# A change to a kernel

A Trainium2 kernel in raw Bass. Each change is traced through the code before it is run; then its result is given, and at the end why.

## The inputs

From the reference program:

~~~python
kernel_name = 'mk_decoder_preln_d1_seqx_r8_393b5d'
~~~

The reference program's inputs, by name, type and shape:

~~~text
x: float32 [16, 128, 256]
ctx_512: float32 [16, 128, 64]
L0_attn_Wq: float32 [256, 2048]
L0_attn_Wk: float32 [256, 512]
L0_attn_Wv: float32 [256, 512]
L0_attn_Wo: float32 [2048, 256]
L0_attn_lam: float32 [16]
L0_xattn_Wq: float32 [2048, 256]
L0_xattn_w_kc_q: float32 [16, 128, 192]
L0_xattn_w_kc_kv: float32 [16, 128, 64]
L0_xattn_W_qr: float32 [16, 192, 64]
L0_xattn_W_kr: float32 [16, 64, 64]
L0_xattn_Wo: float32 [256, 2048]
L0_ffn_gate_w: float32 [16, 256]
L0_ffn_w1: float32 [16, 352, 256]
L0_ffn_w2: float32 [16, 256, 176]
L0_ffn_shared_w1: float32 [704, 256]
L0_ffn_shared_w2: float32 [256, 352]
~~~

## The kernel

This version passes the check below. Parts that the changes do not touch are left out, as marked.

~~~python
import concourse.bass as bass
from concourse import mybir
from contextlib import ExitStack
B, S, DM = 16, 128, 256
KT = DM // 128
CB = 4
NC = B // CB
CW = CB * S
H, HG = 16, 4
NG = H // HG
UN = B
WINDOW = 64
QH = S // 2
SW = HG * S * 3 // 4
# ... lines 15 to 17 left out
XQ, XC = 192, 64
XT = HG * XQ // 128
XP = HG // 2
E, EI, SI, TOPK = 16, 176, 352, 6
# ... lines 22 to 25 left out
RB_QR = RB_KCQ + HG * XQ
# ... lines 27 to 50 left out
def expert_rows(tile):
    at, end = 128 * tile, 128 * tile + 128
    while at < end:
        e = at // EI
        to = min(end, EI * (e + 1))
        yield e, at - 128 * tile, to - 128 * tile
        at = to
def spread_dmas(g):
    return sum(len(list(expert_rows(c_tile(g, t)))) for t in range(SH_N if g == 0 else 0, TG))
def wait(eng, sem, value):
    if isinstance(value, int) and value <= 0:
        return
    eng.wait_ge(sem, value)
def decoder_kernel(nc, x, ctx_in, in_wqk, in_wv, in_wo, in_lam, in_taba, in_rawb, in_tabb, in_kvtab,
# ... lines 65 to 68 left out
    def sem(name):
        return ctx.enter_context(nc.semaphore(name))
    def sb(stack, name, shape, dt=f32):
        return stack.enter_context(nc.sbuf_tensor(name, shape, dt))
    with ctx:
# ... lines 74 to 84 left out
        idb = sb(ctx, "idb", [128, 128], bf16)
        maskf = sb(ctx, "maskf", [128, 128])
        maskb = sb(ctx, "maskb", [128, SW], bf16)
# ... lines 88 to 105 left out
        taba = sb(am, "taba", [128, 6, S])
        ktmp = sb(am, "ktmp", [128, 2, CW])
# ... lines 108 to 112 left out
        qab = sb(am, "qab", [128, 2, 2, HG, CW])
        ea = sb(am, "ea", [128, 2, 2, HG * S])[:, :, :, 0:SW]
        kva = sb(am, "kva", [128, 2, 3, CW])
# ... lines 116 to 168 left out
        ps = ctx.enter_context(nc.psum_tensor("ps", [128, 8, 512], f32))
        def bank(n):
            return ps[:, n, :]
        def quads(ap):
            return ap.rearrange("p (h k) -> p h k", k=S)
# ... lines 174 to 178 left out
        ln_tp, ln_f = sem("ln_transposed"), sem("ln_feature_major")
        ln_h, ln_l, ln_l2 = sem("ln_high"), sem("ln_low_first_tile"), sem("ln_low_second_tile")
        a_raw, a_tab = sem("a_raw_loaded"), sem("a_tables_loaded")
        a_wvl, a_wld = sem("a_wv_loaded"), sem("a_weights_loaded")
# ... lines 183 to 189 stand in the diff
        a_df, a_re, a_dd = sem("a_difference"), sem("a_clipped"), sem("a_denominator")
        a_cb, a_dn = sem("a_norm_ready"), sem("a_weights_normed")
        a_tp, a_pt, a_pv = sem("a_transposed"), sem("a_pt_ready"), sem("a_pv")
        a_woh, a_wol, a_ol = sem("a_wo_high"), sem("a_wo_low"), sem("a_o_low")
# ... lines 194 to 210 left out
        c_cd, c_cw = sem("c_comb_stored"), [sem("c_comb_spread_even"), sem("c_comb_spread_odd")]
        c_sg, c_hs, c_h = sem("c_silu"), sem("c_silu_comb"), sem("c_hidden_ready")
        c_hr, c_l = sem("c_hidden_high"), sem("c_hidden_low")
# ... lines 214 to 222 stand in the diff
                   ("final", 12, 0): [("prep", 0)], ("final", 12, 1): [("prep", 1)],
                   ("final", 13, 0): [("prep", 2)], ("final", 13, 1): [("prep", 3)], ("final", 13, 2): [("prep", 4)],
                   ("final", 14, 0): [("prep", 5)], ("final", 14, 1): [("ln", 5, 0)], ("final", 14, 2): [("ln", 5, 1)],
# ... lines 226 to 240 left out
        def bcast(tab):
            return tab.unsqueeze(1).broadcast_to([128, CB, S])
# ... lines 243 to 256 left out
        def b_split(ap, h):
            first, at = b_rows(h)
            return [ap[:, first:first + 2, :, at:at + 64],
                    ap[:, 4 + first // 2, :, at:at + 64].rearrange("p k (j a) -> p j k a", j=2)]
# ... lines 261 to 265 left out
        def b_slot(u, s, final=False):
# ... lines 267 to 293 left out
        A_S, B_S = [ps[:, 0:2, :], ps[:, 2:4, :]], ps[:, 0:2, 0:XP * S].rearrange("q i (p k) -> q i p k", k=S)
        def early(ap):
            return ap[..., 0:XP * QH].rearrange("... (p k) -> ... p k", k=QH)
        def late(ap):
            return ap[..., XP * QH:SW].rearrange("... (p k) -> ... p k", k=S)
        def a_blocks(ap):
            return [early(ap)[..., p, :] for p in range(XP)] + [late(ap)[..., p, :] for p in range(XP)]
        def by_head(ap):
            return ap.rearrange("p h (b q) -> p b h q", b=2)
        def by_block(ap):
            return ap.rearrange("p (b h q) -> p b h q", b=2, q=QH)
        PTB, OB, YB, PJ, QRB = 4, 5, 6, 7, 7
        C_G, C_U, C_X = [2, 3], [4, 5], [6, 7]
        def ln_bank(c, kt):
            return 2 * (c % 2) + kt
        def ex_before(g, c, t):
            if c < 0:
                g, c = g - 1, c + NC
            if isinstance(g, int) and g <= 0:
# ... lines 313 to 320 left out
        def _(sp):
            for c in range(NC):
# ... lines 323 to 328 left out
                if c == 1:
                    sp.dma_start(taba[:, :, :], in_taba).then_inc(a_tab, 16)
                    for at in (0, QH):
                        sp.dma_start(maskf[at:at + QH, 0:QH], mask[0:QH, 0:QH]).then_inc(s_mask, 16)
                        sp.dma_start(masku[at:at + QH, :], mask[QH:S, :]).then_inc(s_mask, 16)
                    sp.dma_start(wv[:, :, :], in_wv).then_inc(a_wvl, 16)
            sp.dma_start(nlam[:, :], in_lam).then_inc(a_wld, 16)
            sp.dma_start(wo[:, :, :], in_wo).then_inc(a_wld, 16)
            for g in range(NG):
                if g < NG - 1:
# ... lines 339 to 348 stand in the diff
            sp.wait_ge(a_vf, NG * NC)
            sp.wait_ge(a_pf, NG * NC * AW)
            sp.wait_ge(a_k, NG * NC)
            sp.dma_start(kvin[:, :, :], ctx_in.rearrange("b p d -> p b d")).then_inc(b_ctx, 16)
            sp.dma_start(kvtab[:, :, :], in_kvtab).then_inc(b_ctx, 16)
            for at in (0, 64):
                sp.dma_start(tabb[at:at + 64, 0, :, :], in_tabb[0:64, 0]).then_inc(b_ctx, 16)
                sp.dma_start(tabb[at:at + 32, 1, :, :], in_tabb[96:128, 0]).then_inc(b_ctx, 16)
                sp.dma_start(tabb[at + 32:at + 64, 1, :, :], in_tabb[0:32, 1]).then_inc(b_ctx, 16)
                sp.dma_start(tabb[at:at + 32, 2, :, :], in_tabb[64:96, 0]).then_inc(b_ctx, 16)
                sp.dma_start(tabb[at + 32:at + 64, 2, :, :], in_tabb[32:64, 1]).then_inc(b_ctx, 16)
            sp.wait_ge(s_cst2, 2)
            sp.dma_start(gw[:, :, 0:E], in_gate).then_inc(c_gws, 16)
            def cross(taken):
                sp.wait_ge(b_if, taken + 1)
                for at in range(0, 128, 32):
                    to = at + 32 if at % 64 == 0 else at - 32
                    sp.dma_start(qsw[to:to + 32, :, :], qcs[at:at + 32, 0:2, 1, :]).then_inc(b_sw, 16)
# ... lines 367 to 383 left out
            def store_comb(r):
                sp.wait_ge(c_cc, 1)
                for j in range(CB):
                    at = CW * r + S * j
                    sp.dma_start(comb_d[:, at:at + S], combt[E * j:E * (j + 1), r, :]).then_inc(c_cd, 16)
            def spread(g, c):
# ... lines 390 to 393 left out
                wait(sp, c_hs, 0 if (g, c) == (0, 0) else ex_before(g, c - 1, 0))
# ... lines 395 to 414 left out
        def _(pe):
# ... lines 416 to 448 left out
            def a_project(g_to, c, item, fresh, turns=1):
                if turns > 1:
                    wait(pe, a_pf, item + 1 - turns)
                elif item == AV + 1:
                    pe.wait_ge(a_vf, (g_to * NC + c) + 1)
                elif item == 0 and AV == AN - 1:
                    pe.wait_ge(a_vf, g_to * NC + c)
                else:
                    wait(pe, a_pf, (g_to * NC + c) * AW + a_tile(item))
                to = PJ - (item % turns if turns > 1 else 0)
                if item == AV:
                    for j in range(CB):
                        tok = slice(S * (CB * c + j), S * (CB * c + j + 1))
                        for kt in range(KT):
                            last = pe.matmul(quads(bank(to))[:, j, :], xnf[:, kt, tok],
                                             wv[:, kt, bass.ds(g_to * 128, 128)], start=kt == 0, stop=kt == KT - 1)
                else:
                    if fresh:
                        pe.wait_ge(a_lo, g_to * AW + (a_tile(item) + 1))
                    t = slice(128 * a_tile(item), 128 * a_tile(item) + 128)
                    last = three_pass(bank(to), lambda kt: wah[:, kt, t], lambda kt: wal[:, kt, t], c)
                last.then_inc(a_pj, 1)
            def a_unit(g, u, first=False, final=False, drain=False):
                n, c, j = g * UN + u, u // CB, u % CB
                def slot(s):
                    if not drain and (j, s) in A_SLOT and not (final and c == NC - 1):
# ... lines 475 to 477 left out
                        if first and not ahead and A_SLOT[j, s] == 0:
                            ln_ready(c + 1)
                        a_project(g + 1 if ahead else g, (c + 1) % NC, A_SLOT[j, s], ahead)
                    for what in A_EXTRA.get((a_part(first, final, drain), u, s), []):
# ... lines 482 to 489 left out
                        else:
                            ahead = [i for k, i in A_SLOT.items() if k <= (j, s)]
                            if final and c == NC - 1:
                                ahead = []
                            pe.wait_ge(a_pf, (g * NC + (c + 1)) * AW + len([i for i in ahead if i != AV]))
# ... lines 495 to 504 left out
                    for kt in range(KT):
                        ln_turn(2, kt, OB + kt)
                if not drain:
# ... lines 508 to 527 stand in the diff
                    pe.wait_ge(a_dn, n - 1)
                    wait(pe, a_pt, n - 2)
                    if first and u == 2:
                        pe.wait_ge(ln_h, 2 * 2 + KT)
                    if first and u == 2:
                        pe.wait_ge(a_ptz, 1)
                    for p in range(XP):
                        pe.transpose(quads(bank(PTB))[0:QH, p, :], early(ea[:, u % 2, 0, :])[:, p, :], idf[:, :])
                    for p in range(XP):
                        last = pe.transpose(quads(bank(PTB))[:, XP + p, :], late(ea[:, u % 2, 0, :])[:, p, :], idf[:, :])
                    last.then_inc(a_tp, 1)
                slot(1)
                if two:
                    w = (u - 2) % UN
                    pe.wait_ge(a_pt, n - 1)
                    wait(pe, a_ol, n - 2)
                    pe.matmul(bank(OB), quads(kva[:, (w // CB) % 2, 2, :])[:, w % CB, :],
                              pt[:, u % 2, :, :], start=True, stop=True).then_inc(a_pv, 1)
                if not (first and u < 3):
# ... lines 547 to 549 left out
                    wait(pe, a_y, n - 3)
                    for h in range(HG):
                        for i, (o_, w_) in enumerate(((oah, woh), (oah, wol), (oal, woh))):
                            last = pe.matmul(ps[:, YB, 0:DM], o_[:, (u - 3) % 2, h, :], w_[:, h, :],
                                             start=h == 0 and i == 0, stop=h == HG - 1 and i == 2)
                    last.then_inc(a_wo, 1)
                slot(2)
            def b_prep(g_to, t, bk):
                pe.wait_ge(b_raw_s, g_to * 16 + 16)
                if t < HG:
# ... lines 560 to 564 left out
                for k in range(XT // 2):
                    for h, a, w, row in b_segments(XT // 2 * (t - HG) + k):
                        p, i = h // 2, h % 2
                        at = RB_QR + 2 * p * 2 * XQ + XQ * i + a
                        last = pe.matmul(bk[row:row + w, 128 * k:128 * (k + 1)], raw_b[:, at:at + w],
                                         raw_b[:, RB_KR + 128 * p:RB_KR + 128 * (p + 1)], start=True, stop=True)
                return last
            def b_contract(g_to, c, n, steps):
                q = g_to * NC + c
                pe.wait_ge(b_rp, XT // 2 * q + (1 if steps[0] == 0 else 3))
                if steps[0] == 0:
                    wait(pe, b_if, n - 1)
                    wait(pe, b_qs, q)
# ... lines 578 to 587 left out
            def b_do(g_to, c, what, n):
                kind, t = what
                bk = bank(2 + n_par(n))
                wait(pe, b_if, n - 1)
                if kind == "prep":
                    b_prep(g_to, t, bk).then_inc(b_it, 1)
                    return
                if kind == "qr":
                    b_contract(g_to, c, n, (1, 2)).then_inc(b_it, 1)
                    return
                if kind == "qb":
                    if c == 0:
                        pe.wait_ge(b_if, prep_of(g_to, t) + 1)
# ... lines 601 to 616 left out
            def b_unit(g, u, first=False, final=False, drain=False):
                n, c, j = g * UN + u, u // CB, u % CB
                def slot(s):
# ... lines 620 to 638 left out
                    for what in b_slot(u, s, final):
                        ahead = c == NC - 1 or what[0] == "prep"
                        g_to = g + 1 if ahead and what[0] != "wco" else g
# ... lines 642 to 644 left out
                if not drain:
# ... lines 646 to 648 left out
                    wait(pe, b_ex, n)
                    for p in range(XP):
                        for i in range(2):
                            for q in range(2):
                                d, at = slice(64 * i, 64 * i + 64), S * j + 64 * q
# ... lines 654 to 657 left out
                if two:
                    pe.wait_ge(b_dn, n - 1)
                    wait(pe, b_pt, n - 2)
# ... lines 661 to 664 left out
                if not (first and u < 3):
# ... lines 666 to 668 left out
                    wait(pe, b_y, n - 3)
# ... lines 670 to 674 left out
                if two:
                    w = (u - 2) % UN
                    pe.wait_ge(b_pt, n - 1)
                    wait(pe, b_ol, n - 2)
# ... lines 679 to 687 left out
            def c_gate(g, k, c, t):
# ... lines 689 to 691 left out
                if isinstance(g, int) and g == 0 and t == 0:
                    ln_ready(2 * NC + c)
                wait(pe, c_sg, v - 1)
                three_pass(bank(C_G[k % 2]), lambda kt: wch[:, t, 128 * kt:128 * (kt + 1)],
                           lambda kt: wcl[:, t, 128 * kt:128 * (kt + 1)], c).then_inc(c_g, 1)
            def c_up(g, k, c, t):
                v = g * (NC * TG) + k
                wait(pe, c_h, v - 1)
                three_pass(bank(C_U[k % 2]), lambda kt: wch[:, t, 256 + 128 * kt:384 + 128 * kt],
                           lambda kt: wcl[:, t, 256 + 128 * kt:384 + 128 * kt], c).then_inc(c_u, 1)
            def c_logits():
                pe.wait_ge(c_gws, 16)
                pe.wait_ge(ln_h, 3 * NC * KT)
                for kt in range(KT):
                    for c in range(NC):
                        last = pe.matmul(ps[EQ * c:EQ * (c + 1), C_X[0], :], gw[:, kt, :], xnf[:, kt, CW * c:CW * (c + 1)],
                                         start=kt == 0, stop=kt == KT - 1, skip_group_check=True)
                last.then_inc(c_lg, 1)
            def c_token_major():
                pe.wait_ge(c_lt, 1)
                for j in range(CB):
                    last = pe.transpose(quads(bank(C_X[1]))[:, j, :], glt[:, S * j:S * (j + 1)], idf[:, :])
# ... lines 714 to 721 left out
            for c in range(len(A_START)):
# ... lines 723 to 725 left out
                    ln_ready(0)
                for item in A_START[c]:
                    if item == AV:
                        pe.wait_ge(a_wvl, 16)
                    a_project(0, 0, item, True, A_TURNS)
            pe.wait_ge(a_vf, 1)
            pe.wait_ge(s_cst, 3)
            pe.wait_ge(a_wld, 32)
            for u in range(UN):
                a_unit(0, u, first=True)
            for g in range(1, NG - 1):
                for u in range(UN):
# ... lines 738 to 760 left out
            def c_down(v, par, g, c, t):
                pe.wait_ge(c_l, v + 1)
                begin, end = c_ends(g, c, t)
                if begin:
                    wait(pe, c_y, c_runs(g, c, t))
                for j in range(CB):
                    for i, (h_, w_) in enumerate(((hhh, wch), (hhh, wcl), (hhl, wch))):
                        last = pe.matmul(ps[:, j // 2, DM * (j % 2):DM * (j % 2 + 1)],
                                         h_[:, par, S * j:S * (j + 1)], w_[:, t, 2 * KT * 128:RC_T],
                                         start=begin and j % 2 == 0 and i == 0, stop=end and i == 2,
                                         skip_group_check=True)
                last.then_inc(c_dn, 1)
            def c_unit(g, k, c, t, before):
                v = g * (NC * TG) + k
                first = isinstance(g, int) and g == 0
# ... lines 776 to 805 left out
        def _(dve):
            def ln_stats(m):
# ... lines 808 to 821 left out
                dve.tensor_scalar(veps[:, CB * c:CB * (c + 1)], mv[:, CB * c:CB * (c + 1), 1], LN_EPS, None,
                                  ALU.add).then_inc(ln_var, 1)
            def ln_norm(m):
                c = m % NC
                dve.wait_ge(ln_rs, m + 1)
                wait(dve, ln_tp, 2 * (m - 2) + 2)
                for j in range(CB):
                    b = CB * c + j
                    last = dve.tensor_scalar(xnt[:, c % 2, j, :], x_sb[:, b, :], mv[:, b, 0:1], rstd[:, b:b + 1],
                                             ALU.subtract, ALU.mult)
                last.then_inc(ln_xt, 1)
            def ln_low(m):
                tok = slice(CW * (m % NC), CW * (m % NC + 1))
# ... lines 835 to 846 left out
            def a_take(g_to, c, item, turns=1):
                chunk = g_to * NC + c
                if item == AV:
                    return
# ... lines 851 to 857 stand in the diff
                                                 taba[at:at + 64, 3, :].unsqueeze(1).broadcast_to([64, CB, S]),
                                                 ALU.mult)
# ... lines 860 to 868 stand in the diff
                if i == 0:
                    dve.wait_ge(b_ctx, 16 * 12)
                    for d in (0, half):
                        dve.tensor_tensor(kvt[:, :, d:d + half], kvin[:, :, half - d:XC - d],
                                          kvtab[:, 1, d:d + half].unsqueeze(1).broadcast_to([128, B, half]),
                                          ALU.mult).then_inc(b_kv, 1)
                elif i == 1:
                    dve.wait_ge(a_pv, NG * UN - CB)
                    dve.tensor_tensor(kvr[:, :, 0, :], kvin[:, :, :],
                                      kvtab[:, 0, :].unsqueeze(1).broadcast_to([128, B, XC]), ALU.mult).then_inc(b_kv, 1)
                else:
                    dve.wait_ge(b_kv, 3)
                    dve.tensor_tensor(kvr[:, :, 0, :], kvr[:, :, 0, :], kvt[:, :, :], ALU.add).then_inc(b_kv, 1)
# ... lines 882 to 886 left out
            def a_ratio(n, par):
                dve.wait_ge(a_r2, n + 1)
                dve.tensor_tensor(ratio[:, par, :], rec2[:, par, :], sums[:, par, 0:4], ALU.mult).then_inc(a_rt, 1)
            def a_rho(n, par, g):
                dve.wait_ge(a_rt, n + 1)
                dve.tensor_tensor(rho[:, par, :], ratio[:, par, :], nlams[:, bass.ds(g * HG, HG)], ALU.mult)\
                   .then_inc(a_rh, 1)
            def a_diff(n, par):
                dve.wait_ge(a_rh, n + 1)
                for h, (e0, e1) in enumerate(zip(a_blocks(ea[:, par, 0, :]), a_blocks(ea[:, par, 1, :]))):
                    last = dve.scalar_tensor_tensor(out=e0, in0=e1, scalar=rho[:, par, h:h + 1], in1=e0,
                                                    op0=ALU.mult, op1=ALU.add)
                last.then_inc(a_df, 1)
            def a_den(n, par):
                dve.wait_ge(a_re, n + 1)
                dve.scalar_tensor_tensor(out=den[:, par, :], in0=sums[:, par, 0:4], scalar=DIFF_EPS,
                                         in1=rsum[:, par, :], op0=ALU.mult, op1=ALU.add).then_inc(a_dd, 1)
# ... lines 904 to 906 left out
            def add_x(b, done, n, added):
                dve.wait_ge(done, n + 1)
                dve.tensor_tensor(x_sb[:, b, :], ps[:, YB, 0:DM], x_sb[:, b, :], ALU.add).then_inc(added, 1)
            def a_unit(g, u, first=False, final=False, drain=False):
# ... lines 911 to 913 left out
                def slot(s):
                    if not drain and (j, s) in A_SLOT and not (final and c == NC - 1):
# ... lines 916 to 932 left out
                if not (first and u < 3) and not (drain and u >= 3):
                    dve.wait_ge(a_o, n - 2)
                    wait(dve, a_wo, n - 4)
# ... lines 936 to 939 left out
                if not drain:
                    dve.wait_ge(a_sc, n + 1)
                    wait(dve, a_ex, n - 1)
# ... lines 943 to 1004 left out
            def b_unit(g, u, first=False, final=False, drain=False):
                n = g * UN + u
                def slot(s):
                    if drain:
                        return
                    for what in b_slot(u, s, final):
                        to = ("qr", (u // CB + 1) % 2) if what[0] == "qr" else what
# ... lines 1012 to 1014 left out
                if not (first and u < 3) and not (drain and u >= 3):
                    dve.wait_ge(b_o, n - 2)
                    wait(dve, b_wo, n - 4)
# ... lines 1018 to 1020 left out
                if not drain:
                    dve.wait_ge(b_sc, n + 1)
                    wait(dve, b_ex, n - 1)
                    dve.tensor_reduce(negmax[:, u % 2, 0:HG].rearrange("q (i p) -> q i p", i=2), B_S, axis=AX.X,
                                      op=ALU.max, negate=True).then_inc(b_mx, 1)
                if not (first and u < 1) and not (drain and u >= 1):
                    par = (u - 1) % 2
                    dve.wait_ge(b_ex, n)
                    wait(dve, b_dn, n - 2)
                    dve.reciprocal(rsum[:, par, :], sums[:, par, 0:HG]).then_inc(b_rs, 1)
# ... lines 1031 to 1065 left out
            def gate_take():
                dve.wait_ge(c_lm, 1)
                src = ps[:, C_X[1], :].rearrange("p (j c e) -> p c j e", j=CB, c=NC)[:, :, :, 0:E]
                step(dve.tensor_copy(gl[:, :, :].rearrange("p (c j) e -> p c j e", j=CB), src))
            def gate(i):
                flat = "p b e -> p (b e)"
                def over_e(ap):
                    return ap.unsqueeze(2).broadcast_to([128, B, E])
                thr = g8[:, :, TOPK - 1:TOPK].broadcast_to([128, B, E])
                if i == 0:
                    step(dve.tensor_reduce(gmx[:, :], gl[:, :, :], axis=AX.X, op=ALU.max, negate=True))
                    step(dve.tensor_tensor(gl[:, :, :], gl[:, :, :], over_e(gmx[:, :]), ALU.add))
                elif i == 1:
                    dve.wait_ge(c_ge, 1)
                    step(dve.tensor_reduce(gsum[:, :], ge[:, :, :], axis=AX.X, op=ALU.add))
                    step(dve.reciprocal(grec[:, :], gsum[:, :]))
                    step(dve.tensor_tensor(gp[:, :, :], ge[:, :, :], over_e(grec[:, :]), ALU.mult))
# ... lines 1083 to 1085 left out
                else:
                    step(dve.tensor_tensor(ggt[:, :, :], gp[:, :, :], thr, ALU.is_gt))
                    step(dve.tensor_tensor(geq[:, :, :], gp[:, :, :], thr, ALU.is_equal))
                    step(dve.tensor_reduce(gn[:, :], ggt[:, :, :], axis=AX.X, op=ALU.add))
                    step(dve.tensor_scalar(glim[:, :], gn[:, :], -1.0, float(TOPK), ALU.mult, ALU.add))
                    step(dve.tensor_tensor_scan(gcum[:, :, :].rearrange(flat), gone[:, :, :].rearrange(flat),
                                                geq[:, :, :].rearrange(flat), 0.0, ALU.mult, ALU.add))
                    step(dve.tensor_tensor(gcum[:, :, :], gcum[:, :, :], over_e(glim[:, :]), ALU.is_le))
                    step(dve.tensor_tensor(gcum[:, :, :], gcum[:, :, :], geq[:, :, :], ALU.mult))
                    step(dve.tensor_tensor(gcum[:, :, :], gcum[:, :, :], ggt[:, :, :], ALU.add))
                    step(dve.tensor_tensor(gp[:, :, :], gp[:, :, :], gcum[:, :, :], ALU.mult))
# ... lines 1097 to 1101 left out
            dve.wait_ge(a_tab, 16)
            ln_norm(1)
            dve.wait_ge(s_const, 16)
            dve.wait_ge(s_mask, 64)
            dve.tensor_copy(idb[:, :], idf[:, :]).then_inc(s_cst, 1)
# ... lines 1107 to 1113 stand in the diff
                a_take(0, 0, item, turns=A_TURNS)
            ln_low(1)
            for item in A_START[1]:
                a_take(0, 0, item, turns=A_TURNS)
            dve.wait_ge(a_pf, AW)
            dve.memset(quads(bank(PTB))[QH:S, 0:XP, :], 0.0).then_inc(a_ptz, 1)
            ln_stats(2)
            dve.wait_ge(a_wld, 32)
            for i in range(2):
                rows = slice(QH * i, QH * i + QH)
                of_head = nlam[rows, :].rearrange("r (g p i) -> r g p i", p=XP, i=2)[:, :, :, i]
                dve.tensor_scalar(nlams[rows, :].rearrange("r (g b p) -> r g b p", b=2, p=XP),
                                  of_head.unsqueeze(2).broadcast_to([QH, NG, 2, XP]), -1.0, None, ALU.mult)\
# ... lines 1127 to 1153 left out
            def c_add(v, c, added):
                dve.wait_ge(c_dn, v + 1)
                for i in range(2):
                    dst = x_sb[:, CB * c + 2 * i:CB * c + 2 * i + 2, :].rearrange("p b d -> p (b d)")
                    last = dve.tensor_tensor(dst, bank(i), dst, ALU.add)
                last.then_inc(c_y, 1)
            def c_unit(g, k, c, t):
# ... lines 1161 to 1166 left out
                dve.tensor_tensor(hh[:, par, :], bank(C_U[par]), sg[:, par, :], ALU.mult).then_inc(c_h, 1)
# ... lines 1168 to 1187 left out
        def _(act):
            def copy(dst, src):
                return act.activation(dst, src, ACT.Copy)
            def ln_take(m, kt, bk):
                tok = slice(CW * (m % NC), CW * (m % NC + 1))
# ... lines 1193 to 1199 left out
            def a_high(g_to, tile):
                act.wait_ge(a_raw, g_to * 16 + 16)
                copy(a_split_tile(wah, tile), a_raw_tile(tile)).then_inc(a_hi, 1)
            def a_take_v(g_to, c, turns=1):
                act.wait_ge(a_pj, (g_to * NC + c) * AN + (AV + 1))
                copy(quads(kva[:, c % 2, 2, :]), quads(bank(PJ - AV % turns))).then_inc(a_vf, 1)
            def exps(n, u, maps, mx, ex, free, dst):
                par = u % 2
                act.wait_ge(mx, n + 1)
                wait(act, free, n - 1)
                for m in range(maps):
                    for h in range(HG):
                        i = m * HG + h
                        src = a_blocks(A_S[par][:, m, :])[h] if maps == 2 else B_S[:, h // XP, h % XP, :]
                        last = act.activation(dst(m, h), src, ACT.Exp, bias=negmax[:, par, i:i + 1],
                                              accum_out=sums[:, par, i:i + 1])
                last.then_inc(ex, 1)
            def a_unit(g, u, first=False, final=False, drain=False):
                n, c, j = g * UN + u, u // CB, u % CB
                def slot(s):
                    item = A_SLOT.get((j, s))
# ... lines 1221 to 1227 left out
                    for what in A_EXTRA.get((a_part(first, final, drain), u, s), []):
                        if what[0] == "ln":
                            ln_take(what[1], what[2], PJ)
                        elif what[0] == "prep":
                            b_take(0, 0, what, what[1], None, bank(PJ))
                        elif what[0] == "kt2":
# ... lines 1234 to 1240 stand in the diff
                        act.wait_ge(a_wld, 32)
                    wait(act, a_wo, n - 3)
                    copy(woh[:, :, :], wo[:, bass.ds(g * HG, HG), :]).then_inc(a_woh, 1)
                slot(0)
                two = not (first and u < 2) and not (drain and u >= 2)
                if two:
                    act.wait_ge(a_tp, n - 1)
                    wait(act, a_pv, n - 3)
                    copy(pt[:, u % 2, :, :], quads(bank(PTB))).then_inc(a_pt, 1)
                if not (first and u < 1) and not (drain and u >= 1):
                    act.wait_ge(a_df, n)
                    par = (u - 1) % 2
                    wait(act, a_dd, n - 2)
# ... lines 1254 to 1259 left out
                if two:
                    act.wait_ge(a_pv, n - 1)
                    wait(act, a_wo, n - 3)
                    copy(by_head(oah[:, (u - 2) % 2, :, :]), by_block(bank(OB))).then_inc(a_o, 1)
                if not drain and not (final and u >= UN - 2):
                    act.wait_ge(a_ex, n + 1)
                    copy(A_S[u % 2][:, :, 0:SW], maskb[:, :].unsqueeze(1).broadcast_to([128, 2, SW])).then_inc(a_mk, 1)
# ... lines 1267 to 1270 left out
            def b_take(g_to, c, what, n, par, bk=None):
# ... lines 1272 to 1275 left out
                elif kind == "prep" and t < HG:
# ... lines 1277 to 1279 left out
                    for high, src in zip(b_split(wbh, t), b_columns(bk)):
                        last = copy(high, src)
# ... lines 1282 to 1285 left out
            def b_unit(g, u, first=False, final=False, drain=False):
# ... lines 1287 to 1301 left out
                if two:
                    act.wait_ge(b_tp, n - 1)
                    wait(act, b_pv, n - 3)
                    copy(pt[:, u % 2, :, :], quads(bank(PTB))).then_inc(b_pt, 1)
# ... lines 1306 to 1308 left out
                if two:
                    act.wait_ge(b_pv, n - 1)
                    wait(act, b_wo, n - 3)
# ... lines 1312 to 1315 left out
            def c_high(g_to, t):
                act.wait_ge(c_raw_s, g_to * 16 + 32)
# ... lines 1318 to 1354 left out
            def c_unit(g, k, c, t, final=False):
# ... lines 1356 to 1358 left out
                wait(act, c_h, v - 1)
                act.activation(sg[:, par, :], bank(C_G[par]), ACT.Silu).then_inc(c_sg, 1)
                act.wait_ge(c_h, v + 1)
                wait(act, c_dn, v - 1)
# ... lines 1363 to 1390 left out
        def _(pool):
            def ln_rstd(m):
                cs = slice(CB * (m % NC), CB * (m % NC + 1))
                pool.wait_ge(ln_var, m + 1)
                pool.tensor_tensor(rstd[:, cs], veps[:, cs], mhalf[:, cs], ALU.pow).then_inc(ln_rs, 1)
            def ln_low(m):
                tok = slice(CW * (m % NC), CW * (m % NC + 1))
# ... lines 1398 to 1404 left out
                    ln_low(m)
            def a_low(g_to, tile):
                pool.wait_ge(a_hi, g_to * AW + (tile + 1))
                pool.tensor_tensor(a_split_tile(wal, tile), a_raw_tile(tile), a_split_tile(wah, tile).bitcast(f32),
# ... lines 1409 to 1415 stand in the diff
                    last = pool.tensor_tensor(part, part, rden[:, par, XP * i:XP * (i + 1)].unsqueeze(2)
                                              .broadcast_to([128, XP, (QH, S)[i]]), ALU.mult)
                last.then_inc(a_dn, 1)
            def norm(n, par, ready, done, src, rec):
                pool.wait_ge(ready, n + 1)
                pool.tensor_tensor(src[:, par, :, :], src[:, par, :, :],
                                   rec[:, par, :].unsqueeze(2).broadcast_to([128, HG, S]), ALU.mult).then_inc(done, 1)
            def a_unit(g, u, first=False, final=False, drain=False):
# ... lines 1424 to 1435 left out
                    ln_rstd(5)
                if final and u == 15:
                    ln_low(5)
                if drain and u == 0:
# ... lines 1440 to 1451 stand in the diff
                        if item != AV:
                            a_low(g + 1, a_tile(item))
            def c_low(g_to, t):
                pool.wait_ge(c_hi, g_to * TG + (t + 1))
# ... lines 1456 to 1462 left out
            a_low(0, 1)
            ln_rstd(1)
            ln_low(0)
            for tile in range(2, AW):
# ... lines 1467 to 1472 stand in the diff
                a_unit(0, u, first=True)
            with pool.Fori(1, NG - 1) as g:
                for u in range(UN):
                    a_unit(g, u)
            for u in range(UN):
                a_unit(NG - 1, u, final=True)
            def rope(g_to, c, j, item):
                pool.wait_ge(b_if, item + 1)
                f, s = b_at(2 * j), b_at(2 * j + 1)
                pool.tensor_tensor(qcs[:, f, 0, :], qcs[:, f, 0, :], qcs[:, s, 1, :], ALU.add)
                pool.tensor_tensor(qcs[:, s, 0, :], qcs[:, s, 0, :], qcs[:, f, 1, :], ALU.add).then_inc(b_rp, 1)
            def tails(g_to, c):
                pool.wait_ge(b_sw, 64 * (g_to * NC + (c + 1)))
                pool.tensor_tensor(qcs[:, 0:2, 0, :], qcs[:, 0:2, 0, :], qsw[:, :, :], ALU.add).then_inc(b_rp, 1)
# ... lines 1487 to 1536 left out
            def c_scale(g, c, t):
# ... lines 1538 to 1542 left out
                pool.tensor_tensor(sg[:, par, :], sg[:, par, :], cw[:, c % 2, t, :], ALU.mult).then_inc(c_hs, 1)
# ... lines 1544 to 1557 left out
def _tables(np):
    f = np.float32
    pos = np.arange(S, dtype=f)
    def table(dim, rep):
        inv = (f(1.0) / np.power(f(10000.0), np.arange(0, dim, 2, dtype=f) / f(dim))).astype(f)
        ang = (pos[:, None] * inv[None, :]).astype(f).astype(np.float64)
        cos, sin = np.cos(ang), np.sin(ang)
        if rep:
            return np.repeat(cos, 2, axis=1), np.repeat(sin, 2, axis=1)
# ... lines 1567 to 1573 stand in the diff
    b_tab = np.stack([np.tile(cq, (2, 1)).reshape(3, 128, S), np.tile(sq, (2, 1)).reshape(3, 128, S)])
    b_tab = b_tab.transpose(2, 1, 0, 3)
    ck, sk = table(XC, True)
    sk = np.concatenate([-sk[:, :XC // 2], sk[:, XC // 2:]], axis=1)
    kv = np.stack([ck, sk], axis=1)
    q, k = np.arange(S)[:, None], np.arange(S)[None, :]
    mask = np.where((k <= q) & (k >= q - WINDOW + 1), 0.0, NEG)
    sel = np.zeros((CG + 1, 128, TG, 128))
    for g in range(CG + 1):
        for t in range(TG):
            for i in range(128):
                e = ((g % CG) * TG + t) * 128 + i
                rows = [e // EI + E * m for m in range(3)] if e < E * EI else [3 * E]
                sel[g, rows, t, i] = 1.0
    to = lambda a: np.ascontiguousarray(a.astype(f))
    return to(a_tab), to(b_tab), to(kv), to(mask), to(np.eye(128)), sel.astype(f)
def kernel(**inputs):
    import numpy as np
    import concourse.bacc as _bacc
    from concourse.bass_utils import run_bass_kernel_spmd as _run
    w = {k: np.asarray(v) for k, v in inputs.items()}
    a_tab, b_tab, kvtab, mask, ident, sel = _tables(np)
    f = np.float32
    def rows(a):
        return a.reshape(KT, 128, -1).transpose(1, 0, 2)
    def again(a):
        return np.concatenate([a, a[:1]], axis=0)
    wq, wk, wv = w["L0_attn_Wq"], w["L0_attn_Wk"], w["L0_attn_Wv"]
    a_wqk = []
    for g in range(NG):
        k = wk[:, 128 * g:128 * (g + 1)]
        a_wqk.append(rows(np.concatenate([k[:, :64], k[:, :64], k[:, 64:], k[:, 64:],
                                          wq[:, 512 * g:512 * (g + 1)]], axis=1)))
    a_wv = rows(wv)
    a_wo = w["L0_attn_Wo"].reshape(H, 128, DM).transpose(1, 0, 2)
    a_lam = np.broadcast_to(w["L0_attn_lam"][None, :], (128, H))
# ... lines 1610 to 1613 left out
    b_raw = np.zeros((NG, 128, RB_N), f)
    for g in range(NG):
        for i in range(HG):
# ... lines 1617 to 1653 left out
~~~

## The check

Each version is built for the chip and then run in the instruction-level simulator with its race detector on. The run must end, and the outputs must be finite and agree with the reference within bounds. A version can fail by a data race, a semaphore race, a deadlock, NaN or inf, wrong values, a read of memory that it has not written, or a refusal by the build. The simulator fills memory that was never written with NaN and refuses most reads of bytes that still belong to an earlier tile.

## Change 1, to the kernel above

~~~diff
--- before.py
+++ after.py
@@ -183,7 +183,7 @@
         a_hi, a_lo = sem("a_w_high"), sem("a_w_low")
         a_vf = sem("a_values_taken")
         a_pj, a_pf, a_k = sem("a_projected"), sem("a_projection_taken"), sem("a_k_ready")
-        a_kd, a_tn = sem("a_k_copied"), sem("a_table_negated")
+        a_qx, a_qr, a_tn = sem("a_q_sines_crossed"), sem("a_q_rotated"), sem("a_table_negated")
         a_sc, a_mx, a_ex = sem("a_scores"), sem("a_negmax"), sem("a_exp")
         a_mk = sem("a_mask_in_place")
         a_r2, a_rt, a_rh = sem("a_rec2"), sem("a_ratio"), sem("a_rho")
@@ -214,9 +214,9 @@
         c_dn, c_y = sem("c_down_done"), sem("c_x_added")
         s_out, s_cst2, c_gws = sem("out_stored"), sem("mhalf_ready"), sem("c_gate_weights_loaded")
         block = ctx.enter_context(nc.Block())
-        A_ITEMS = ["k", "q0", "q1", "q2", "v", "q3"]
+        A_ITEMS = ["k", "q0", "q1", "q2", "q3", "v"]
         AN, AV = len(A_ITEMS), A_ITEMS.index("v")
-        A_SLOT = {(0, 1): 0, (1, 0): 1, (1, 1): 2, (2, 1): 3, (3, 0): 4, (3, 1): 5}
+        A_SLOT = {(0, 0): 0, (0, 1): 1, (1, 0): 2, (1, 1): 3, (2, 0): 4, (3, 0): 5}
         AW = AN - 1
         A_EXTRA = {("first", 3, 0): [("ln", 3, 0)], ("first", 7, 0): [("ln", 3, 1)],
                    ("final", 11, 0): [("ln", 4, 0)], ("final", 11, 1): [("ln", 4, 1)],
@@ -339,10 +339,11 @@
                     sp.wait_ge(a_lo, g * AW + AW)
                     sp.dma_start(raw_a[:, :, :], in_wqk[g + 1]).then_inc(a_raw, 16)
                 for c in range(NC):
-                    sp.wait_ge(a_k, g * NC + c + 1)
-                    for m in range(2):
-                        for at in (0, 64):
-                            sp.dma_start(kva[at:at + 64, c % 2, m, :], ktmp[64 * m:64 * m + 64, 0, :]).then_inc(a_kd, 16)
+                    for h in range(HG if g or c else 0):
+                        sp.wait_ge(a_pf, (g * NC + c) * AW + (h + 2))
+                        for to, at in ((64, 0), (0, 64)):
+                            sp.dma_start(qab[to:to + 64, 1 - c % 2, 1, h, :], qab[at:at + 64, c % 2, 1, h, :])\
+                              .then_inc(a_qx, 16)
             sp.wait_ge(a_woh, NG)
             sp.wait_ge(a_wol, NG)
             sp.dma_start(raw_b[:, :], in_rawb[0]).then_inc(b_raw_s, 16)
@@ -508,20 +509,21 @@
                     if j == 0:
                         pe.wait_ge(a_pf, (g * NC + (c + 1)) * AW)
                         pe.wait_ge(a_vf, g * NC + (c + 1))
-                        pe.wait_ge(a_kd, 64 * (g * NC + (c + 1)))
+                        pe.wait_ge(a_k, g * NC + (c + 1))
+                        pe.wait_ge(a_qr, HG * (g * NC + (c + 1)))
                     wait(pe, a_mk, n - 1)
                     tok = slice(S * j, S * (j + 1))
-                    for m in range(2):
-                        sc = A_S[u % 2][:, m, 0:SW]
-                        if first and u < 2:
-                            pe.matmul(sc, idb[:, :], maskb[:, :], start=True, stop=False, skip_group_check=True)
-                        for at, to, keys in ((QH, late(sc), S), (0, early(sc), QH)):
-                            for h in range(HG):
-                                rows = slice(QH * (h % 2), QH * (h % 2) + QH)
-                                last = pe.matmul(to[rows, h // 2, :],
-                                                 qab[:, c % 2, m, h, S * j + at:S * j + at + QH],
-                                                 kva[:, c % 2, m, S * j:S * j + keys],
-                                                 start=False, stop=at == 0, skip_group_check=True)
+                    if first and u < 2:
+                        for m in range(2):
+                            pe.matmul(A_S[u % 2][:, m, 0:SW], idb[:, :], maskb[:, :], start=True, stop=False,
+                                      skip_group_check=True)
+                    for at, part, keys in ((QH, late, S), (0, early, QH)):
+                        for m, h in ((0, 0), (1, 1), (0, 1), (1, 0), (0, 2), (1, 3), (0, 3), (1, 2)):
+                            rows, d = slice(QH * (h % 2), QH * (h % 2) + QH), slice(64 * m, 64 * m + 64)
+                            last = pe.matmul(part(A_S[u % 2][:, m, 0:SW])[rows, h // 2, :],
+                                             qab[d, c % 2, 0, h, S * j + at:S * j + at + QH],
+                                             kva[d, c % 2, 0, S * j:S * j + keys],
+                                             start=False, stop=at == 0, skip_group_check=True)
                     last.then_inc(a_sc, 1)
                 two = not (first and u < 2) and not (drain and u >= 2)
                 if two:
@@ -851,7 +853,7 @@
                 dve.wait_ge(a_pj, chunk * AN + (item + 1))
                 src, par = quads(bank(PJ - (item % turns if turns > 1 else 0))), c % 2
                 if item == 0:
-                    wait(dve, a_kd, 64 * chunk)
+                    wait(dve, a_k, chunk)
                     dve.tensor_tensor(quads(ktmp[:, 0, :]), src, bcast(taba[:, 4, :]), ALU.mult)
                     for to_, at in ((64, 0), (0, 64)):
                         last = dve.tensor_tensor(quads(ktmp[to_:to_ + 64, 1, :]), src[at:at + 64],
@@ -860,9 +862,14 @@
                     last.then_inc(a_pf, 1)
                     return
                 h = a_tile(item) - 1
-                to = ((qab[:, par, 0, h, :], 0), (qab[:, par, 1, h, :], 1))
-                for dst, tab in to:
-                    last = dve.tensor_tensor(quads(dst), src, bcast(taba[:, tab, :]), ALU.mult)
+                dve.tensor_tensor(quads(qab[:, par, 0, h, :]), src, bcast(taba[:, 0, :]), ALU.mult)
+                if turns == 1:
+                    last = dve.tensor_tensor(quads(qab[:, par, 1, h, :]), src, bcast(taba[:, 1, :]), ALU.mult)
+                else:
+                    for to_, at in ((64, 0), (0, 64)):
+                        last = dve.tensor_tensor(quads(qab[to_:to_ + 64, 1 - par, 1, h, :]), src[at:at + 64],
+                                                 taba[at:at + 64, 1, :].unsqueeze(1).broadcast_to([64, CB, S]),
+                                                 ALU.mult)
                 last.then_inc(a_pf, 1)
             def kv_step(i):
                 half = XC // 2
@@ -1107,7 +1114,7 @@
             dve.tensor_copy(early(maskb[:, :]), maskf[:, 0:QH].unsqueeze(1).broadcast_to([128, XP, QH]))\
                .then_inc(s_cst, 1)
             dve.tensor_copy(late(maskb[:, :]), masku.unsqueeze(1).broadcast_to([128, XP, S])).then_inc(s_cst, 1)
-            dve.tensor_scalar(taba[64:128, 0, :], taba[64:128, 0, :], -1.0, None, ALU.mult).then_inc(a_tn, 1)
+            dve.tensor_scalar(taba[64:128, 1, :], taba[64:128, 1, :], -1.0, None, ALU.mult).then_inc(a_tn, 1)
             dve.tensor_scalar(taba[:, 3, :], taba[:, 3, :], -1.0, None, ALU.mult).then_inc(a_tn, 1)
             dve.wait_ge(a_tn, 2)
             for item in A_START[0]:
@@ -1234,7 +1241,7 @@
                             r = what[1]
                             act.wait_ge(b_kvp, r + 1)
                             if r == 0:
-                                act.wait_ge(a_sc, NG * UN - CB)
+                                act.wait_ge(a_sc, NG * UN - CB + 1)
                             copy(kt2[:, CB * r:CB * (r + 1), :], quads(bank(PJ))).then_inc(b_kvc, 1)
                 if u == 3 and not drain:
                     if first:
@@ -1409,7 +1416,16 @@
                                    ALU.subtract).then_inc(a_lo, 1)
             def a_keys(g_to, c):
                 pool.wait_ge(a_pf, (g_to * NC + c) * AW + 1)
-                pool.tensor_tensor(ktmp[:, 0, :], ktmp[:, 0, :], ktmp[:, 1, :], ALU.add).then_inc(a_k, 1)
+                pool.tensor_tensor(kva[:, c % 2, 0, :], ktmp[:, 0, :], ktmp[:, 1, :], ALU.add).then_inc(a_k, 1)
+            def a_queries(g_to, c, heads):
+                for h in heads:
+                    if isinstance(g_to, int) and g_to == 0 and c == 0:
+                        pool.wait_ge(a_pf, h + 2)
+                    else:
+                        pool.wait_ge(a_qx, 32 * (g_to * (NC * HG) + (HG * c + h + 1 - HG)))
+                    q = qab[:, c % 2, 0, h, :]
+                    pool.tensor_tensor(q, q, qab[:, 1 - c % 2, 1, h, :], ALU.add).then_inc(a_qr, 1)
+            A_TURNED = [(), (0,), (1, 2), (3,)]
             def a_norm(n, par):
                 pool.wait_ge(a_cb, n + 1)
                 for i, part in enumerate((early(ea[:, par, 0, :]), late(ea[:, par, 0, :]))):
@@ -1440,12 +1456,13 @@
                     ln_rstd(6)
                 if drain:
                     return
-                if final and c >= NC - 2:
-                    if u == UN - 2 * CB:
-                        a_keys(g, NC - 1)
+                if final and c == NC - 1:
                     return
                 if j == 0:
                     a_keys(g + 1 if c == NC - 1 else g, (c + 1) % NC)
+                a_queries(g + 1 if c == NC - 1 else g, (c + 1) % NC, A_TURNED[j])
+                if final:
+                    return
                 if 0 < u - CB * (NC - 2) <= CB:
                     for s in range(2):
                         item = A_SLOT.get(((u - 1) % CB, s), AV)
@@ -1467,6 +1484,7 @@
                 a_low(0, tile)
             a_keys(0, 0)
             ln_low(1)
+            a_queries(0, 0, range(HG))
             ln_rstd(2)
             ln_rstd(3)
             for u in range(UN):
@@ -1567,7 +1585,7 @@
         return cos, sin
     c, s = (t.T for t in table(128, False))
     cc = lambda a, b: np.concatenate([a, b], axis=0)
-    a_tab = np.stack([cc(c, s) / 8, cc(s, c) / 8, cc(c, -c), cc(-s, s), cc(c, c), cc(s, s)], axis=1)
+    a_tab = np.stack([cc(c, c) / 8, cc(s, s) / 8, cc(c, -c), cc(-s, s), cc(c, c), cc(s, s)], axis=1)
     cq, sq = (t.T for t in table(XQ, True))
     half = XQ // 2
     sq = np.concatenate([sq[half:], -sq[:half]], axis=0)
~~~

### Trace

**Step 1. The hunks.**
- Semaphores: `a_kd` goes, `a_qx` (crossing DMAs) and `a_qr` (Pool rotation) come.
- `A_ITEMS` puts `v` last, so AV is 5. `A_SLOT` moves items earlier: k (0,0), q0 (0,1), q1 (1,0), q2 (1,1), q3 (2,0), v (3,0).
- SP: the four ktmp→kva DMAs per chunk give way to two qab→qab DMAs per head, each raising `a_qx` by 16.
- PE: scores use K=64 operands, partitions 64m, into banks `A_S[u%2][:, m]`; new waits on `a_k` and `a_qr`.
- DVE `a_take`: waits `a_k` for ktmp; sines go to qab index 1, swapped directly when turns > 1.
- `a_tn`: the negation moves to table 1.
- ACT: the kt2 wait rises by 1.
- Pool: `a_keys` writes kva; `a_queries` is new and runs by `A_TURNED`, with prologue and final flow adjusted.
- `a_tab` tables 0 and 1 change.

**Step 2. Is the algebra intact?** Table 0 is [c;c]/8. Table 1 is [s;s]/8 with rows 64:128 negated, so [s;-s]/8. The sine product is [q0 s; -q1 s]. Swapped by DMA or by the direct writes it becomes [-q1 s; q0 s]. Pool adds it: [q0 c - q1 s; q1 c + q0 s]. The old map 0 contracted q0 c - q1 s with the rotated first key half and map 1 contracted q0 s + q1 c with the second. The new rows `64*m` give the same sums. Key: table 3 negated is [s;-s], swapped and added to k[c;c], written whole to `kva[:, c % 2, 0, :]`. The values agree.

**Step 3. Are the PE operands legal, and do row tiles share a bank?** Both operands start at partition 64m, and output rows start at 0 or 64. The Trainium skill's PSUM page forbids two row tiles writing one bank at once. Here m=0 writes bank 0 or 2 and m=1 writes bank 1 or 3, so each row tile keeps its own bank. The full-height mask matmul uses all the rows, and MATMULs complete in program order. Each start=False matmul adds to the mask as before. No fault is found here.

**Step 4. Buffer reuse in qab.** Chunk c DVE writes `qab[:, par, 1, h]`. This is the slice Pool reads for chunk c-1, since 1-(c-1)%2 equals c%2. What orders the two? q0 of chunk c is projected at slot (0,1) of the preceding chunk's first unit, after PE passed `pe.wait_ge(a_qr, HG * (g * NC + (c + 1)))` in that unit. DVE follows through `a_pj`. The DMA destination `1 - c % 2` was the previous chunk's DMA source. Pool had waited for that DMA before raising `a_qr`. This reuse holds if the `a_qx` wait itself is sound.

**Step 5. ktmp and kva reuse.** `wait(dve, a_k, chunk)` means Pool has read ktmp for all earlier chunks. kva for chunk c+1 overwrites chunk c-1. `a_keys` needs `a_pf` of the key item, whose matmul follows the last scores of chunk c-1 in PE order, so its completion covers them. Closed by `pool.wait_ge(a_pf, (g_to * NC + c) * AW + 1)`.

**Step 6. Counts on a_qx.** Chunk (0,0) issues none (`HG if g or c else 0`). Chunk (0,1), head 0: Pool waits 32*(4+0+1-4)=32; head 3 waits 128. Chunk (0,2), head 0: 160. Chunk (1,0), head 0: 32*(16+1-4)=416, and 12 earlier heads give 384, plus 32. The last, (3,3) head 3, waits 32*60, and SP issues 60 heads. Totals match, so no deadlock comes from the arithmetic.

**Step 7. Can other increments meet those waits?** SP for one head:
`sp.wait_ge(a_pf, (g * NC + c) * AW + (h + 2))`, then two DMAs, each `.then_inc(a_qx, 16)`.
For chunk (0,1), head 0 needs `a_pf` 7 and head 1 needs 8. Nothing on SP waits for head 0's DMAs before head 1's are issued. Does `a_pf` 8 depend on them indirectly? q1 is projected at slot (1,0), in PE unit 1. `a_project` waits `a_pf` 7, which is DVE's take of q0. DVE's take of q1 waits only `a_pj` and writes qab heads of its own. Neither waits on `a_qx` or on Pool's `a_qr` for chunk 1. PE's `a_qr` wait comes only at j == 0 of unit 4. Pool's `A_TURNED[1]` handles head 0 in unit 1, and PE's slot (1,0) does not need that result.

So head 0's and head 1's four DMAs can be in flight together. Pool waits `a_qx >= 32` and then reads `qab[:, 0, 1, 0, :]`. The DMA page states that each of up to 16 engines adds its own part, that completion is not FIFO per issuing engine, and that two DMAs in flight sharing one semaphore can pass an intermediate wait early. The value 32 can be made of part of head 0's increments and part of head 1's.

**Step 8. A middle trip.** In unit j=2, `A_TURNED[2]` is (1, 2). Pool waits 64 for head 1, then 96 for head 2. q2 was projected at (1,1) and q3 may already be taken at (2,0). Heads 1, 2 and 3 can all be outstanding against wait 64. Head 3's 128 is the full chunk total. The next chunk's DMAs come only after PE passed the `a_qr` wait, so that last wait alone is clean. Three of four waits in every chunk from (0,1) on are exposed.

**Step 9. Comparison with the removed code.** The old `a_kd` waits were 64 per chunk, and DVE held ktmp until `a_kd` 64*chunk, so the next four DMAs could not start before the previous four had landed. That protection went with the block. `c_cw` still keeps an even and an odd semaphore for spreads.

**Step 10. PJ bank at the first unit.** With AV last, chunk (0,1)'s k waits only `a_vf` 1. It writes bank 7 at slot (0,0), while prologue item 4 may have been in bank 7 if `A_TURNS` is 2 or 4. `A_TURNS`, `A_START`, `ln_ready` and PE's `slot(0)` position are left out, so this stays a possible data race, not settled.

**Step 11. ACT and the final part.** In final, Pool returns ahead of the keys and queries only for c == NC-1, so the chunk 3 keys and queries are still produced at units 8 to 11. `A_TURNED` covers all four heads before unit 12. The kt2 wait of NG*UN-CB+1 places ACT after unit 12's scores, which follow the waits for chunk 3. No hang appears.

**Step 12. Weighing.** The values, shapes and totals hold. The certain defect on the printed lines is the shared `a_qx` with intermediate waits while later heads' DMAs may be in flight. It arises from chunk (0,1). The PJ bank matter is possible but rests on unseen lines. The forecast is a semaphore race on `a_qx`.

Verdict before the run: it fails with a semaphore race (chance of passing: 12 in 100).

### Result

The version failed with a data race.

~~~text
PsumBankConflict: PSUM bank conflict (core 0): PE WRITE(ps) and the earlier DVE READ(ps) both use PSUM bank 7, partitions 0-31, and nothing orders them: the earlier instruction is DVE instruction #47 and engine PE is only synchronized with DVE instructions through #45.
Prior Instruction I-8249 : DVE TensorTensor out=[dt.float32@qab_set+531968:[[8192, 64], [1, 512]]] in=[dt.float32@ps_set+3584:[[4096, 64], [1, 512]], dt.float32@taba_set+128:[[768, 64], [0, 4], [1, 128]]] op=AluOpType.mult 
Current Instruction I-623 :  PE Matmult wait:S[a_values_taken]>=1 out=[dt.float32@ps_set+3584:[[4096, 128], [1, 512]]] in=[dt.float32r@xnh_set+512:[[4096, 128], [1, 512]], dt.float32r@wah_set:[[1536, 128], [1, 128]]] start_tensor_calc=True stop_tensor_calc=False tile_size=(128, 128) tile_position=(0, 0) 
~~~

## Trying a fix

Step 10's possible race is real: DVE #47 reads q3, item 4, from bank 7 (`qab_set+531968`). In its branch PE's chunk-1 k waits only `a_vf` 1, and PE is synchronized only through #45. Its branch needs `a_pf` as well. Step 7's separate `a_qx` race needs one semaphore per head.

~~~diff
--- before.py
+++ after.py
@@ -184,5 +184,6 @@
         a_vf = sem("a_values_taken")
         a_pj, a_pf, a_k = sem("a_projected"), sem("a_projection_taken"), sem("a_k_ready")
-        a_qx, a_qr, a_tn = sem("a_q_sines_crossed"), sem("a_q_rotated"), sem("a_table_negated")
+        a_qx = [sem(f"a_q_sines_crossed_{h}") for h in range(HG)]
+        a_qr, a_tn = sem("a_q_rotated"), sem("a_table_negated")
         a_sc, a_mx, a_ex = sem("a_scores"), sem("a_negmax"), sem("a_exp")
         a_mk = sem("a_mask_in_place")
@@ -344,5 +345,5 @@
                         for to, at in ((64, 0), (0, 64)):
                             sp.dma_start(qab[to:to + 64, 1 - c % 2, 1, h, :], qab[at:at + 64, c % 2, 1, h, :])\
-                              .then_inc(a_qx, 16)
+                              .then_inc(a_qx[h], 16)
             sp.wait_ge(a_woh, NG)
             sp.wait_ge(a_wol, NG)
@@ -454,4 +455,5 @@
                     pe.wait_ge(a_vf, (g_to * NC + c) + 1)
                 elif item == 0 and AV == AN - 1:
+                    wait(pe, a_pf, (g_to * NC + c) * AW)
                     pe.wait_ge(a_vf, g_to * NC + c)
                 else:
@@ -1423,5 +1425,5 @@
                         pool.wait_ge(a_pf, h + 2)
                     else:
-                        pool.wait_ge(a_qx, 32 * (g_to * (NC * HG) + (HG * c + h + 1 - HG)))
+                        pool.wait_ge(a_qx[h], 32 * (g_to * NC + c))
                     q = qab[:, c % 2, 0, h, :]
                     pool.tensor_tensor(q, q, qab[:, 1 - c % 2, 1, h, :], ALU.add).then_inc(a_qr, 1)
~~~

Five `a_pf` increments cover q3 before chunk 1's k overwrites bank 7, and DVE reaches them in its prologue, so no hang follows. Each head's semaphore gains 32 per chunk from chunk 1, matching 32 times the chunk number; the next pair starts only after PE's `a_qr` wait. Three more semaphores are needed. The larger risk is an unprinted wait that protects bank 7 between the extra items and the moved k projection. Chance of passing: 66 in 100.

The patched version passed the check.

The run confirms that the patched version passes; it was not run on a chip. The `a_pf` wait cures the race on bank 7. In later chunks it probably adds no order, because the v projection already waits on `a_pf`, though `a_tile` is left out. The `a_qx[h]` hunks keep the crossing of heads in flight, for three more semaphores, but no run tested them alone.

## Why change 1 failed

The PSUM page of the Trainium skill gives the rule: two engines' accesses to one bank and 32-partition quadrant must be kept apart by a semaphore, so PE may write there only after the reader is done.

Moving `v` last makes AV 5. That enables the dormant branch `elif item == 0 and AV == AN - 1`. `a_vf` 1 shows only that ACT took v. The prologue v waited for `a_pf` 6 − turns; with turns 2 or 4 it was in bank 6, so that wait did not have to cover q3 in bank 7. Before the change AV was 4, so k took the `else` wait of `a_pf` 5, and stood at slot (0,1), after the scores' wait.

On a chip the missing order could overwrite the query before DVE reads it, or raise `PSUM_COLLISION`. The skill page says the hardware does not arbitrate (not run).

The trace in hindsight. Step 10 reached the right place and stopped: "`A_TURNS`, `A_START`, `ln_ready` and PE's `slot(0)` position are left out, so this stays a possible data race". The printed code goes further. With turns 2 or 4, q3 is in bank 7; with 3, q2 is. The message, with q3 in bank 7, leaves 2 or 4. The v wait of `a_pf` 6 − turns does not cover q3. All PE lines from the scores to `slot(1)` are printed and hold no `slot(0)`, so it runs before the scores and their `a_pf` wait.

Step 12 therefore ranked wrongly. The k of chunk 1 precedes q0 of chunk 1, and so every crossing DMA. Step 9 leaned on what the old block protected for `a_kd` and never asked which wait the reorder took from k.

Steps 7 and 8 stand: other heads' increments can meet an intermediate wait on the shared `a_qx`, being ordered neither after that wait nor after the increments it counts. The failing run stopped earlier and does not show it. The patched version lacks that fault, having one `a_qx[h]` per head.

To carry over. When a reorder changes which item is last or first on a shared PSUM bank, check, above all in a prologue where items rotate over several banks, that the newly selected wait covers every engine that still reads that bank.
